# A change to a kernel

A Trainium2 kernel in raw Bass. Each change is traced through the code before it is run; then its result is given, and at the end why.

## The inputs

From the reference program:

~~~python
kernel_name = 'mk_xattn_ffn_d1_seqx_r4_6466b8'
~~~

The reference program's inputs, by name, type and shape:

~~~text
x: float32 [16, 128, 512]
ctx_2048: float32 [16, 128, 512]
L0_xattn_Wq: float32 [512, 512]
L0_xattn_Wk: float32 [128, 512]
L0_xattn_Wv: float32 [128, 512]
L0_xattn_Wfc: float32 [512, 512]
L0_xattn_bfc: float32 [512]
L0_ffn_w_gating: float32 [2, 512, 2048]
L0_ffn_w_linear: float32 [2048, 512]
~~~

## The kernel

This version passes the check below. Parts that the changes do not touch are left out, as marked.

~~~python
from contextlib import ExitStack
import concourse.bass as bass
from concourse import mybir
F32 = mybir.dt.float32
F32R = mybir.dt.float32r
F16 = mybir.dt.float16
BF16 = mybir.dt.bfloat16
FP8 = mybir.dt.float8e4
ALU = mybir.AluOpType
ACT = mybir.ActivationFunctionType
AX_X = mybir.AxisListType.X
AX_XY = mybir.AxisListType.XY
P = 128
D = 512
KT = D // P
BATCHES = 16
SEQ = 128
NB = 2
TOK = NB * SEQ
NP = BATCHES // NB
RING = 4 * NB
HEADS, GROUPS, HD = 32, 8, 16
HPG = HEADS // GROUPS
PAIRS = GROUPS // 2
HIDDEN = 2048
HT = HIDDEN // P
# ... lines 27 to 29 left out
TILES = NB * GROUPS
LAG = 3
PBUF = LAG + 1
# ... lines 33 to 36 left out
USES = HEADS // UHEADS
SUMS = NB * USES
CHUNK = 1024
# ... lines 40 to 87 stand in the diff
    seq += [(("S", 0, 0, s), name) for s, name in enumerate(("O0", "O1", "A0", "A1", "G0", "G1", "O0", "O1"))]
    seq += [(("M", 0, 0), "T0")]
    seq += [(("S", 0, 1, s), name) for s, name in enumerate(("A0", "A1", "G0", "G1", "A0", "A1", "G0", "G1"))]
# ... lines 91 to 100 left out
    at, last, in_front = {}, {}, {}
    for key, name in seq:
        at[key] = name
# ... lines 104 to 107 left out
def xattn_ffn_kernel(nc, x_d, ctx_d, w_d, bfc_d, out_d):
    ctx = ExitStack()
    with ctx:
        def sb(name, shape, dt):
            return ctx.enter_context(nc.sbuf_tensor(name, shape, dt))
# ... lines 113 to 115 left out
        wv = sb("wv", [P, KT, 2, P], F32R)
# ... lines 117 to 122 stand in the diff
        ident8 = sb("ident8", [P, P], FP8)
# ... lines 124 to 128 left out
        xr = sb("xr", [P, RING, D], F32)
# ... lines 130 to 135 left out
        with nc.sbuf_tensor("raw", [P, PAIRS, CHUNK], F32) as raw:
            pass
        qs = sb("qs", [P, PAIRS, HPG, TOK], F32R)
        ks = sb("ks", [P, 2, PAIRS, 2, TOK], F32R)
        vt = sb("vt", [P, 2, NB, GROUPS, VW], BF16)
# ... lines 141 to 148 stand in the diff
        mneg = sb("mneg", [P, NB, P], F32R)
        mrow = sb("mrow", [32, NB, P], F32R)
# ... lines 151 to 164 stand in the diff
        rstd1 = sb("rstd1", [P, NB], F32)
        bn2 = sb("bn2", [P, NB, 6], F32)
        mv2 = sb("mv2", [P, NB, 2], F32)
        var2 = sb("var2", [P, NB], F32)
        rstd2 = sb("rstd2", [P, NB], F32)
        bank = [ctx.enter_context(nc.psum_tensor(f"bank{i}", [P, D], F32)) for i in range(8)]
        A, T, O, G = bank[0:2], bank[2:4], bank[4:6], bank[6:8]
        bank_named = {f"{name}{n}": pair[n] for name, pair in (("A", A), ("T", T), ("O", O), ("G", G)) for n in range(2)}
        up_bank = [(G[0], G[1]), (O[0], O[1])]
        x_in = [sem(f"x_in{r}") for r in range(RING)]
        c_in = sem("c_in")
        w_in = {name: sem(f"w_in_{name}") for name in dict.fromkeys(W_PLACE)}
# ... lines 177 to 194 left out
        s_done, max_ok, mT_done, mrow_ok = sem("s_done"), sem("max_ok"), sem("mT_done"), sem("mrow_ok")
        st_done, p32_ok, phi_ok, plo_ok = sem("st_done"), sem("p32_ok"), sem("phi_ok"), sem("plo_ok")
        pv_done, orec_ok, osum_ok, ao_ok = sem("pv_done"), sem("orec_ok"), sem("osum_ok"), sem("ao_ok")
        aoT_done, aoT_hi, aoT_lo, fc_done = sem("aoT_done"), sem("aoT_hi"), sem("aoT_lo"), sem("fc_done")
        x1_ok, stat2, mv2_ok, var2_ok, rstd2_ok, xn2_ok, x2T_done, x2T_ok = (
            sem("x1_ok"), sem("stat2"), sem("mv2_ok"), sem("var2_ok"), sem("rstd2_ok"), sem("xn2_ok"),
            sem("x2T_done"), sem("x2T_ok"))
        gate_done, ff_done, ff_ok, gelu_ok, prod_ok, act_ok = (
            sem("gate_done"), sem("ff_done"), sem("ff_ok"), sem("gelu_ok"), sem("prod_ok"), sem("act_ok"))
        lin_done, out_ok = sem("lin_done"), sem("out_ok")
        def tok(i):
            return slice(i * SEQ, (i + 1) * SEQ)
        def chunk_place(c):
# ... lines 208 to 215 stand in the diff
            if c < W_LIN:
                return wgate8[:, c - W_GATE, :, :, :].rearrange("p k a n -> p (k a n)")
            h = 2 * (c - W_LIN)
# ... lines 219 to 221 left out
        def chunk_free(c):
            if c < W_GATE:
                return w_lo[c], W_PARTS[c]
            return (w_cast, W_CLAMPED.index(c) + 1) if c in W_CLAMPED else (w_conv, W_DVE.index(c) + 1)
        def last_of(name):
            return max(c for c in range(CHUNKS) if W_PLACE[c] == name)
# ... lines 228 to 243 left out
            return bank_named[BANK_AT[key]]
# ... lines 245 to 251 stand in the diff
            return cx[:, part, :, :]
# ... lines 253 to 259 stand in the diff
        @block.sync
        def _(sp):
            def load_chunk(c):
                before = [e for e in range(c) if W_PLACE[e] == W_PLACE[c]]
                if before:
                    sp.wait_ge(*chunk_free(before[-1]))
                sp.dma_start(chunk_place(c), w_d[c]).then_inc(chunk_in(c)[0], 16)
            def load_x(q):
                for b in (NB * q, NB * q + 1):
                    r = b % RING
                    if b >= RING:
                        sp.wait_ge(stored[r], 16 * (b // RING))
                    elif f"x{r - r % 2}" in W_PLACE:
                        sp.wait_ge(*chunk_free(last_of(f"x{r - r % 2}")))
                    sp.dma_start(xr[:, r, :], x_d[b]).then_inc(x_in[r], 16)
# ... lines 275 to 278 left out
            def mask_k(q):
                sp.wait_ge(k_hi, 2 * (q + 1))
                sp.wait_ge(s_done, TILES * q)
                for hp in range(PAIRS):
                    rows = slice(32 * hp, 32 * hp + 32)
                    sp.dma_start(kmask[rows, hp, :, :].bitcast(F32), khl[rows, 0, :, :].bitcast(F32)).then_inc(k_masked, 16)
# ... lines 285 to 292 left out
            def stack_q(q, hp):
# ... lines 294 to 300 left out
                for slot, part in enumerate((0, 1, 0)):
                    sp.dma_start(qs[32 * slot:32 * slot + 32, hp, :, :].bitcast(F32),
                                 cq[32 * hp:32 * hp + 32, part, :, :].bitcast(F32)).then_inc(q_stacked[hp], 16)
# ... lines 304 to 309 left out
            def store(b):
                sp.wait_ge(out_ok, b + 1)
                sp.dma_start(out_d[b], xr[:, b % RING, :]).then_inc(stored[b % RING], 16)
            load_ctx(0)
            load_chunk(W_KV)
            load_x(0)
# ... lines 316 to 372 stand in the diff
        @block.tensor
        def _(pe):
            def three(out, a, b, first, last):
# ... lines 376 to 381 left out
            def project_k(q, lo, hi):
                if lo == 0:
                    if q == 0:
                        pe.wait_ge(*chunk_free(W_KV))
                    pe.wait_ge(c_lo, 2 * (q + 1))
                    take_bank("K", q)
                for k in range(lo, hi):
                    mm = three(bank_of("K", q)[:, 0:TOK], [wk[:, p, k, :] for p in range(2)],
# ... lines 390 to 410 left out
            def project_q(q, j, lo, hi):
# ... lines 412 to 420 left out
                for k in range(lo, hi):
                    mm = three(out, [wq[:, p, k, j * P:(j + 1) * P] for p in range(2)],
                               [project_source(q, p)[:, k, :] for p in range(2)], k == 0, k == KT - 1)
                if j % 2 and hi == KT:
                    mm.then_inc(q_done, 1)
            def scores(q, i, s):
                j, half = divmod(s, 2)
                if i == 0 and s == 0:
                    pe.wait_ge(*((k_masked, 16 * PAIRS * q) if q else (k_masked_first, 1)))
                if i == 0 and s % SBANKS in (0, SBANKS // 2):
# ... lines 431 to 437 stand in the diff
                    take_bank("S", q, i, s)
                pe.matmul(bank_of("S", q, i, s)[:, :], cq[:, 0, j, tok(i)], kmask[:, 2 * half:2 * half + 2, :, tok(i)],
                          start=True, stop=True).then_inc(s_done, 1)
            def turn_max(q, i):
# ... lines 442 to 451 stand in the diff
                if g == 0:
# ... lines 453 to 457 left out
                if i == 0 and g % 2 == 0:
# ... lines 459 to 471 stand in the diff
            def weigh_values(p, n):
                i, g = divmod(n, GROUPS)
                m = n // 2
                if n == 0:
                    pe.wait_ge(v_ok, p + 1)
# ... lines 477 to 485 stand in the diff
                    out = O[m % 2][:, c:c + VW]
                    pe.matmul(out, plo[:, (TILES * p + n) % PBUF, j * SEQ:(j + 1) * SEQ], vt[:, p % 2, i, g, :],
                              start=True, stop=False)
                    mm = pe.matmul(out, phi[:, (TILES * p + n) % PBUF, j * SEQ:(j + 1) * SEQ], vt[:, p % 2, i, g, :],
                                   start=False, stop=True)
                mm.then_inc(pv_done, 1)
            def turn_out(b):
                p = b // NB
                if b == BATCHES - 1:
                    pe.wait_ge(x2T_ok, b)
                elif not chain_in_e(b):
# ... lines 497 to 504 stand in the diff
                mm.then_inc(aoT_done, 1)
            def project_out(b, lo, hi):
                if lo == 0:
                    if b == 0:
                        pe.wait_ge(*chunk_free(W_FC))
                        pe.wait_ge(*chunk_free(W_FC + 1))
                    if b == BATCHES - 1:
                        pe.wait_ge(x1_ok, b)
                    elif not chain_in_e(b):
                        pe.wait_ge(phi_ok, TILES * (b // NB + 1))
                        if b // NB + 1 < NP:
                            pe.wait_ge(max_ok, early_done(b // NB + 1, "T1"))
                    pe.wait_ge(aoT_lo, b + 1)
                for k in range(lo, hi):
                    mm = three(chain_banks(b)[1][:, :], [aoT[:, h, k, :] for h in range(2)],
                               [wfc[:, h, k, :] for h in range(2)], k == 0, k == KT - 1)
                if hi == KT:
                    mm.then_inc(fc_done, 1)
            def turn_x2(b):
                if b == 0:
                    pe.wait_ge(ident8_ok, 1)
                if chain_in_e(b):
# ... lines 527 to 575 stand in the diff
                for half in range(2):
                    if n == S_K[half]:
                        project_k(q, 2 * half, 2 * half + 2)
# ... lines 579 to 581 left out
                for i in range(NB):
                    if n == S_X[i]:
# ... lines 584 to 590 stand in the diff
            for i in range(NB):
# ... lines 592 to 600 left out
            turn_max(0, 0)
# ... lines 602 to 615 stand in the diff
                    for at, b in downs:
                        if at <= n < at + GROUPS:
                            down(b, 2 * (n - at), 2 * (n - at) + 2)
                    if q < NP:
                        prepare(q, n)
# ... lines 621 to 666 stand in the diff
                act.wait_ge(*chunk_in(c))
# ... lines 668 to 670 left out
            def square_hi(c, w, h):
# ... lines 672 to 677 stand in the diff
                    act.wait_ge(c_in, 16 * (q + 1))
                    if q == 1:
                        act.wait_ge(v_done, 1)
                    elif q:
                        act.wait_ge(q_done, 2 * q)
                act.copy(cx[:, 0, 2 * h:2 * h + 2, :], cin[:, 2 * h:2 * h + 2, :]).then_inc(c_hi, 1)
# ... lines 684 to 714 left out
            def max_rows(q, i):
                act.wait_ge(mT_done, NB * q + i + 1)
                if q:
                    act.wait_ge(m_stacked[i], 16 * MAX_ROWS * q)
# ... lines 719 to 728 stand in the diff
                act.activation(p32[:, e % P32BUF, :], T[n % 2][:, :], ACT.Exp, scale=QUARTER).then_inc(p32_ok, 1)
                if e >= PBUF:
                    act.wait_ge(pv_done, e - PBUF + 1)
                act.activation(phi[:, e % PBUF, :], T[n % 2][:, :], ACT.Exp, scale=QUARTER).then_inc(phi_ok, 1)
            def out_hi(b):
                act.wait_ge(aoT_done, b + 1)
                if b:
                    act.wait_ge(fc_done, b)
# ... lines 737 to 745 stand in the diff
                if u >= 2:
                    act.wait_ge(prod_ok, u - 1)
                act.activation(gate[:, u % 2, :], up_bank[u % 2][0][:, :], ACT.Gelu_apprx_tanh).then_inc(gelu_ok, 1)
            def ff_out(u):
                act.wait_ge(ff_done, u + 1)
                act.copy(ff[:, u % 2, :], up_bank[u % 2][1][:, :]).then_inc(ff_ok, 1)
# ... lines 752 to 755 left out
            def select_rows(b):
                if b == 0:
                    act.wait_ge(consts, 1)
                sel = max_sel[SROWS:P, :, 0:1].rearrange("p (o a) n -> p o a n", o=1)
                act.copy(ks[SROWS:P, b, :, :, :], sel.broadcast_to([P - SROWS, PAIRS, 2, TOK])).then_inc(sel_in, 1)
# ... lines 761 to 777 left out
            half = KT * P
# ... lines 779 to 788 left out
            square_hi(W_Q + 1, wq, 1)
            for i in range(NB):
# ... lines 791 to 825 stand in the diff
# ... lines 826 to 833 left out
# ... lines 834 to 865 stand in the diff
# ... lines 866 to 949 left out
            def residual(b):
# ... lines 951 to 954 left out
                dve.tensor_tensor(x1, x1, chain_banks(b)[1][:, :], ALU.add).then_inc(x1_ok, 1)
# ... lines 956 to 958 left out
                dve.bn_aggr(mv2[:, i, :], bn2[:, i, :]).then_inc(mv2_ok, 1)
                dve.wait_ge(mv2_ok, b + 1)
                dve.tensor_scalar(var2[:, i:i + 1], mv2[:, i, 1:2], EPS, None, ALU.add).then_inc(var2_ok, 1)
# ... lines 962 to 981 stand in the diff
                dve.wait_ge(lin_done, b + 1)
                dve.tensor_tensor(x1, x1, lin_bank(b)[:, :], ALU.add).then_inc(out_ok, 1)
            half = KT * P
# ... lines 985 to 1005 left out
            for s in range(SBANKS):
# ... lines 1007 to 1032 stand in the diff
                            norm_stats(q)
# ... lines 1034 to 1037 left out
                        for i in range(NB):
                            if n == S_NORM + 2:
                                norm_apply(q, i)
# ... lines 1041 to 1068 stand in the diff
                            maxima(q, *divmod(s, SBANKS))
# ... lines 1070 to 1086 stand in the diff
                pool.wait_ge(var1_ok, q + 1)
                pool.tensor_tensor(rstd1[:, :], var1[:, :], half_neg[:, :], ALU.pow).then_inc(rstd1_ok, 1)
            def norm2_rstd(b):
                i = b % NB
                pool.wait_ge(var2_ok, b + 1)
                pool.tensor_tensor(rstd2[:, i:i + 1], var2[:, i:i + 1], half_neg[:, 0:1], ALU.pow).then_inc(rstd2_ok, 1)
# ... lines 1093 to 1119 left out
            def square_low(c, w, h):
                rows = slice(2 * h, 2 * h + 2)
                weight_low(c, w[:, 1, rows, :], chunk_place(c).rearrange("p (k n) -> p k n", k=2), w[:, 0, rows, :])
            def chunk_clamp(c):
                pool.wait_ge(*chunk_in(c))
                pool.tensor_scalar(chunk_place(c), chunk_place(c), FP8_MAX, -FP8_MAX, ALU.min, ALU.max).then_inc(w_clamp, 1)
# ... lines 1126 to 1139 left out
            half = KT * P
# ... lines 1141 to 1144 left out
                add_bias(0, i)
# ... lines 1146 to 1160 stand in the diff
                    if q < NP:
                        if n == S_NORM:
                            norm_rstd(q)
                        if n == S_V[1] + 2:
# ... lines 1165 to 1179 stand in the diff
            norm2_rstd(BATCHES - 1)
def kernel(**inputs):
# ... lines 1182 to 1191 left out
    wfc = host("L0_xattn_Wfc").T.reshape(KT, P, D).transpose(1, 0, 2)
    gate = host("L0_ffn_w_gating").reshape(2, KT, P, HT, P).transpose(3, 2, 1, 0, 4)
# ... lines 1194 to 1209 left out
~~~

## The check

Each version is built for the chip and then run in the instruction-level simulator with its race detector on. The run must end, and the outputs must be finite and agree with the reference within bounds. A version can fail by a data race, a semaphore race, a deadlock, NaN or inf, wrong values, a read of memory that it has not written, or a refusal by the build. The simulator fills memory that was never written with NaN and refuses most reads of bytes that still belong to an earlier tile. The race detector takes semaphore waits and drains, with what follows from them, as order. Queue order serves between TensorE's matmuls and transposes, except in the row-tile case below; on another engine it does not order a compute instruction's write after an earlier compute instruction's read, whatever the distance. It also counts as data races, when nothing orders them, two engines on one PSUM bank and 32-partition quadrant, reads included; two matmuls from different row tiles of one tiling mode into one bank and quadrant; and two Pool instructions in which different Q7 cores both read or both write the same 16 partitions, the cores being counted from each operand's start partition. A wait on an engine's compute instruction covers its earlier compute instructions. Most reads of SBUF or PSUM bytes last written under another tensor's name are refused, padding included.

## Change 1, to the kernel above

~~~diff
--- before.py
+++ after.py
@@ -40,48 +40,41 @@
 MAX_ROWS = 2
 SROWS = 96
 SBANKS = 2 * HPG
-UH = 4
-UPB = HT // UH
+UH = 2
+UNITS = HT // UH
 W_KV, W_Q, W_FC, W_GATE, W_LIN = 0, 1, 3, 5, 5 + HT
 CHUNKS = W_LIN + HT // 2
 STAGES = 3
-W_PLACE = ["q0", "q1", "q2", "st0", "st1", "p0", "p1", "st2", "x4", "x6", "g0", "g1"]
-W_AHEAD, W_FREE = 2, len(W_PLACE)
-W_PLACE += ["st0", "st1", "st2", "x4", "x6", "g0", "g1", "st0", "st1"]
-W_PLACE += [("st2", "x6", "st0", "st1")[n % 4] for n in range(CHUNKS - W_LIN)]
-W_DVE = [8, 10, 12, 14, 16, 18, 20] + list(range(W_LIN, CHUNKS, 2))
+W_PLACE = ["q0", "q1", "q2", "st0", "st1", "st2", "x4", "x6", "l0", "g0", "g1", "l1"]
+W_FREE = len(W_PLACE)
+W_PLACE += ["st0", "st1", "st2", "l0", "g0", "g1", "st0", "st1", "l1"]
+W_PLACE += [("st0", "st1", "st2")[n % 3] for n in range(CHUNKS - W_LIN)]
+W_DVE = [6, 8, 9, 10, 17, 18, 19, 20]
 W_CLAMPED = [c for c in range(W_GATE, CHUNKS) if c not in W_DVE]
-CLAMP_SLOTS = ((2, 5, 8, 10, 12, 14, 16), (3, 5, 8, 11))
-DVE_SLOTS = ((3, 5, 7, 9, 11, 13, 15), (3, 5, 8, 11))
+CLAMP_SLOTS = ((2, 5), ())
+DVE_SLOTS = ((3, 6, 11, 14), (4, 7, 12, 15))
+CLAMPS_UP = (tuple(range(6)), tuple(range(8)))
+W_LOADS = (((), range(12, 16), range(16, 18), range(18, 21)), ((), range(21, 23), range(23, 27), range(27, CHUNKS)))
 W_PARTS = (2, 1, 1, 1, 1)
 SLOTS = TILES + LAG + 1
 S_MAX = 3
 S_K, S_V, S_X = (0, 1), (2, 3), (5, 6)
-S_Q = {True: tuple(range(7, 15)), False: tuple(range(8, 16))}
-M_UNIT, M_UNIT_0 = 5 / 8, 2
-S_EARLY = {True: {16: 1, 17: 1, 18: 2}, False: {15: 1, 16: 1, 17: 1, 18: 2}}
-M_EARLY = {True: {17: 1, 18: 1}, False: {16: 1, 17: 1, 18: 1}}
-EARLY_BANK = {True: ("T0", "T1"), False: ("G1", "T0", "T1")}
+S_Q = tuple(range(8, 16))
+M_UNIT = 5
+S_EARLY = {15: 1, 16: 1, 17: 1, 18: 2}
+M_EARLY = {16: 1, 17: 1, 18: 1}
+EARLY_BANK = ("G1", "T0", "T1")
 BIAS_SLOT = (5, 8)
 S_NORM = 0
+FC_SLOT = (8, 12)
 LAST_TURN2 = 14
-CHAIN_E = {True: dict(turn=13, project=(14, 14, 15, 15), residual=16, rstd=16, norm=16, turn2=18),
-           False: dict(turn=0, project=(4, 5, 6, 7), residual=8, rstd=8, norm=9, turn2=11)}
-def up_batches(p):
-    if p < 0:
-        return []
-    got = [b for b in (NB * p - 1, NB * p) if b >= 0]
-    return got + [NB * p + 1] if p == NP - 1 else got
+CHAIN_E = dict(turn=0, project=(4, 5, 6, 7), residual=8, rstd=8, norm=9, turn2=11)
 def down_slots(p):
-    got = up_batches(p - 1)
-    return list(zip((0, GROUPS + 1) if len(got) > 1 else (GROUPS + 1,), got))
-def units_through(p):
-    return UPB * sum(len(up_batches(r)) for r in range(p + 1))
+    return [(0, NB * (p - 2)), (GROUPS + 1, NB * (p - 2) + 1)] if p >= 2 else []
 def chain_in_e(b):
-    return b == 0 or (b % NB == 1 and b < BATCHES - 1)
+    return b % NB == 1 and b < BATCHES - 1
 def early_bank(q, i, s):
-    names = EARLY_BANK[q == 1]
-    return names[s] if q and i == 0 and s < len(names) else None
+    return EARLY_BANK[s] if q and i == 0 and s < len(EARLY_BANK) else None
 def bank_sequence():
     seq = [(("X", 0, 0), "G0"), (("X", 0, 1), "G1"), (("K", 0), "A0"), (("V", 0), "A1"),
            (("Q", 0, 0), "T0"), (("Q", 0, 1), "T1")]
@@ -117,6 +110,8 @@
         wq = sb("wq", [P, 2, KT, D], F32R)
         wfc = sb("wfc", [P, 2, KT, D], F32R)
         wgate8 = sb("wgate8", [P, HT, KT, 2, P], FP8)
+        with nc.sbuf_tensor("raw_l", [P, 2, CHUNK], F32) as raw_l:
+            pass
         wlin8 = sb("wlin8", [P, HT, D], FP8)
         bias = sb("bias", [P, D], F32)
         ident = sb("ident", [P, P], F32)
@@ -141,8 +136,6 @@
         vhalf = sb("vhalf", [P, NB, P], F32)
         vsum = sb("vsum", [P, NB, P], F32)
         vrest = sb("vrest", [P, NB, P], F32)
-        with nc.sbuf_tensor("raw_p", [P, 3, CHUNK], F32) as raw_p:
-            pass
         p32 = sb("p32", [P, P32BUF, HPG * SEQ], F32)
         phi = sb("phi", [P, PBUF, HPG * SEQ], F16)
         plo = sb("plo", [P, PBUF, HPG * SEQ], F16)
@@ -151,14 +144,14 @@
         osum = sb("osum", [P, 2, P], F32)
         ao = sb("ao", [P, NB, D], F32)
         aoT = sb("aoT", [P, 2, KT, P], F32R)
-        xn2 = sb("xn2", [P, NB, D], FP8)
-        x2T = sb("x2T", [P, NB, KT, P], FP8)
+        xn2 = sb("xn2", [P, D], FP8)
+        x2T = sb("x2T", [P, 2 * NB, KT, P], FP8)
         with nc.sbuf_tensor("raw_g", [P, 2, CHUNK], F32) as raw_g:
             pass
-        gate = sb("gate", [P, 2, UH * SEQ], BF16)
-        ff = sb("ff", [P, 2, UH * SEQ], BF16)
-        prod = sb("prod", [P, 2, UH * SEQ], BF16)
-        act8 = sb("act8", [P, NB, HT, SEQ], FP8)
+        gate = sb("gate", [P, 2, UH * TOK], BF16)
+        ff = sb("ff", [P, 2, UH * TOK], BF16)
+        prod = sb("prod", [P, 2, UH * TOK], BF16)
+        act8 = sb("act8", [P, HT, NB, SEQ], FP8)
         bn1 = sb("bn1", [P, NB, 6], F32)
         mv1 = sb("mv1", [P, NB, 2], F32)
         var1 = sb("var1", [P, NB], F32)
@@ -208,8 +201,8 @@
             name = W_PLACE[c]
             if name[0] == "s":
                 return stage[:, int(name[2]), :]
-            if name[0] in "qpg":
-                return {"q": raw, "p": raw_p, "g": raw_g}[name[0]][:, int(name[1]), :]
+            if name[0] in "qlg":
+                return {"q": raw, "l": raw_l, "g": raw_g}[name[0]][:, int(name[1]), :]
             r = int(name[1])
             return xr[:, r:r + 2, :].rearrange("p b n -> p (b n)")
         def chunk_fp8(c):
@@ -245,7 +238,7 @@
         def m_bank(q, i):
             return T[1] if q and i == 0 else bank_of("M", q, i)
         def early_done(q, name):
-            return TILES * q + EARLY_BANK[q == 1].index(name) + 1
+            return TILES * q + EARLY_BANK.index(name) + 1
         def project_source(q, part):
             if q == 0:
                 return ks[:, 1, :, :, :].rearrange("p (u h) a n -> p u (h a) n", u=2)[:, part, :, :]
@@ -253,7 +246,7 @@
         def chain_banks(b):
             return (G[1], G[1], G[1]) if chain_in_e(b) else (T[0], T[1], T[0])
         def lin_bank(b):
-            if b >= BATCHES - 3:
+            if b >= BATCHES - 2 * NB:
                 return A[b % 2]
             return G[0]
         block = ctx.enter_context(nc.Block())
@@ -316,57 +309,47 @@
             for c in range(W_Q, W_FC):
                 load_chunk(c)
             sp.dma_start(bias[:, :], bfc_d.partition_broadcast(P)).then_inc(b_in, 16)
-            for c in range(W_FC, W_GATE):
-                load_chunk(c)
             load_x(1)
             load_ctx(1)
-            for c in range(W_GATE, W_GATE + W_AHEAD):
+            for c in range(W_FC, W_FC + 3):
                 load_chunk(c)
             for hp in range(PAIRS):
                 stack_k(0, hp)
             stack_q(0, PAIRS - 2)
             stack_max(0, 0)
             stack_q(0, PAIRS - 1)
-            for c in range(W_GATE + W_AHEAD, W_FREE):
+            for c in range(W_FC + 3, W_FREE):
                 load_chunk(c)
             for p in range(NP):
                 q = p + 1
-                downs = up_batches(p - 1)
+                downs = down_slots(p)
                 stack_max(p, 1)
-                if p == 1:
-                    for c in range(W_LIN + 4, CHUNKS):
+                if q < NP:
+                    mask_k(q)
+                    for c in W_LOADS[p][0] if p < 2 else ():
                         load_chunk(c)
-                if q < NP:
-                    if p == 0:
-                        for c in range(W_FREE, W_FREE + 5):
-                            load_chunk(c)
-                    mask_k(q)
-                    if p == 0:
-                        for c in range(W_FREE + 5, W_LIN):
-                            load_chunk(c)
                     for hp in range(PAIRS):
                         stack_k(q, hp)
                     if q + 1 < NP:
                         load_ctx(q + 1)
-                    if p == 0:
-                        load_chunk(W_LIN)
-                for b in downs[:1]:
+                    for c in W_LOADS[p][1] if p < 2 else ():
+                        load_chunk(c)
+                for at, b in downs[:1]:
                     store(b)
-                if p and q + 1 < NP:
-                    load_x(q + 1)
                 if q < NP:
                     for hp in range(PAIRS):
                         stack_q(q, hp)
-                for b in downs[1:]:
+                for at, b in downs[1:]:
                     store(b)
-                if p == 0:
-                    for c in range(W_LIN + 1, W_LIN + 4):
-                        load_chunk(c)
+                if q + 1 < NP:
+                    load_x(q + 1)
+                for c in W_LOADS[p][2] if p < 2 else ():
+                    load_chunk(c)
                 if q < NP:
                     stack_max(q, 0)
-                if p == 0:
-                    load_x(2)
-            for b in up_batches(NP - 1):
+                for c in W_LOADS[p][3] if p < 2 else ():
+                    load_chunk(c)
+            for b in range(BATCHES - 2 * NB, BATCHES):
                 store(b)
             for r in range(RING):
                 sp.wait_ge(stored[r], 16 * (BATCHES // RING))
@@ -431,7 +414,7 @@
                     pe.wait_ge(q_hi, 2 * q + j // 2 + 1)
                 name = early_bank(q, i, s)
                 if name == "G1":
-                    pe.wait_ge(x2T_ok, NB * (q - 1))
+                    pe.wait_ge(*((x2T_ok, NB * (q - 1)) if q >= 2 else (max_ok, TILES)))
                 elif name:
                     pe.wait_ge(phi_ok, TILES * q - 1 + int(name[1]))
                 else:
@@ -442,10 +425,8 @@
                 pe.wait_ge(max_ok, TILES * q + SBANKS * (i + 1))
                 if i or q == 0:
                     take_bank("M", q, i)
-                elif q >= 2:
+                else:
                     pe.wait_ge(x1_ok, NB * (q - 1) + 1)
-                elif q:
-                    pe.wait_ge(phi_ok, TILES * q)
                 pe.transpose(m_bank(q, i)[:, 0:P], mneg[:, i, :].bitcast(F32), ident[:, :]).then_inc(mT_done, 1)
             def scores_t(p, n):
                 i, g = divmod(n, GROUPS)
@@ -459,13 +440,11 @@
                     pe.wait_ge(q_stacked[g // 2], 16 * 3 * (p + 1))
                 if n >= 2:
                     pe.wait_ge(phi_ok, TILES * p + n - 1)
-                elif p >= 2:
+                elif p:
                     if n == 0:
                         pe.wait_ge(x2T_ok, NB * (p - 1) + 1)
                     else:
                         pe.wait_ge(x1_ok, NB * (p - 1) + 1)
-                elif p == 1:
-                    pe.wait_ge(phi_ok, TILES * p - 1 + n)
                 rows = slice(0, SROWS + MAX_ROWS)
                 pe.matmul(T[n % 2][:, :], ks[rows, p % 2, g // 2, g % 2, tok(i)], qs[rows, g // 2, :, tok(i)],
                           start=True, stop=True).then_inc(st_done, 1)
@@ -477,9 +456,11 @@
                 if n % 2 == 0:
                     if m >= 2:
                         pe.wait_ge(ao_ok, SUMS * p + m - 1)
+                    elif p >= 2:
+                        pe.wait_ge(gelu_ok, UNITS * (p - 1))
+                        pe.wait_ge(ff_ok, UNITS * (p - 1))
                     elif p:
-                        pe.wait_ge(gelu_ok, units_through(p - 1))
-                        pe.wait_ge(ff_ok, units_through(p - 1))
+                        pe.wait_ge(ao_ok, SUMS * p - 1 + m)
                 pe.wait_ge(plo_ok, TILES * p + n + 1)
                 for j in range(HPG):
                     c = (HPG * (n % 2) + j) * VW
@@ -497,8 +478,10 @@
                     pe.wait_ge(phi_ok, TILES * (p + 1) - 1)
                     if p + 1 < NP:
                         pe.wait_ge(max_ok, early_done(p + 1, "T0"))
-                elif b:
-                    pe.wait_ge(ff_ok, units_through(p) - 1)
+                elif b == 1:
+                    pe.wait_ge(max_ok, early_done(1, "G1"))
+                else:
+                    pe.wait_ge(ff_ok, UNITS * p - 1)
                 pe.wait_ge(ao_ok, USES * (b + 1))
                 for k in range(KT):
                     mm = pe.transpose(chain_banks(b)[0][:, k * P:(k + 1) * P], ao[:, b % NB, k * P:(k + 1) * P], ident[:, :])
@@ -527,49 +510,49 @@
                     pe.wait_ge(x1_ok, b + 1)
                 pe.wait_ge(xn2_ok, b + 1)
                 for k in range(KT):
-                    mm = pe.matmul(chain_banks(b)[2][:, k * P:(k + 1) * P], xn2[:, b % NB, k * P:(k + 1) * P], ident8[:, :],
+                    mm = pe.matmul(chain_banks(b)[2][:, k * P:(k + 1) * P], xn2[:, k * P:(k + 1) * P], ident8[:, :],
                                    start=True, stop=True)
                 mm.then_inc(x2T_done, 1)
-            def up(p, k, part):
-                b, v = up_batches(p)[k // UPB], k % UPB
-                u = UPB * b + v
+            def up(r, v, part):
+                u = UNITS * r + v
                 out = up_bank[u % 2][part]
                 if part == 0:
-                    if b == 0:
+                    if r == 0:
                         for c in range(W_GATE + UH * v, W_GATE + UH * (v + 1)):
                             pe.wait_ge(*chunk_free(c))
                     if v == 0:
-                        pe.wait_ge(x2T_ok, b + 1)
-                if k >= 2:
+                        pe.wait_ge(x2T_ok, NB * (r + 1))
+                if v >= 2 or r == NP - 1:
                     pe.wait_ge(ff_ok if part else gelu_ok, u - 1)
-                elif k == 1:
-                    pe.wait_ge(ao_ok, SUMS * (p + 1) - 1 + part)
-                elif p:
-                    pe.wait_ge(out_ok, up_batches(p - 1)[-1] + 1)
-                    if part and p + 1 < NP:
-                        pe.wait_ge(max_ok, early_done(p + 1, "G1"))
+                elif v == 1:
+                    pe.wait_ge(ao_ok, SUMS * (r + 2) - 1 + part)
+                else:
+                    if r and not part:
+                        pe.wait_ge(out_ok, NB * r)
+                    if part and r + 2 < NP:
+                        pe.wait_ge(max_ok, early_done(r + 2, "G1"))
+                pair = slice(NB * (r % 2), NB * (r % 2) + NB)
                 for h in range(UH):
                     for kk in range(KT):
-                        mm = pe.matmul(out[:, h * SEQ:(h + 1) * SEQ], wgate8[:, UH * v + h, kk, part, :], x2T[:, b % NB, kk, :],
+                        mm = pe.matmul(out[:, h * TOK:(h + 1) * TOK], wgate8[:, UH * v + h, kk, part, :], x2T[:, pair, kk, :],
                                        start=kk == 0, stop=kk == KT - 1)
                 mm.then_inc(ff_done if part else gate_done, 1)
             def down(b, lo, hi):
                 if lo == 0:
-                    pe.wait_ge(act_ok, UPB * (b + 1))
-                    if b == BATCHES - 1:
+                    pe.wait_ge(act_ok, UNITS * (b // NB + 1))
+                    if b >= BATCHES - NB:
                         pe.wait_ge(out_ok, b - 1)
-                    elif b >= BATCHES - 3:
+                    elif b >= BATCHES - 2 * NB:
                         pe.wait_ge(mrow_ok, BATCHES)
+                    elif b % NB:
+                        pe.wait_ge(out_ok, b)
                     else:
-                        if b % NB or b == 0:
-                            pe.wait_ge(gelu_ok, units_through((b + 1) // NB) - 1)
-                        else:
-                            pe.wait_ge(out_ok, b)
+                        pe.wait_ge(gelu_ok, UNITS * (b // NB + 1) - 1)
                 if b == 0:
                     for c in range(W_LIN + lo // 2, W_LIN + (hi + 1) // 2):
                         pe.wait_ge(*chunk_free(c))
                 for h in range(lo, hi):
-                    mm = pe.matmul(lin_bank(b)[:, :], act8[:, b % NB, h, :], wlin8[:, h, :], start=h == 0, stop=h == HT - 1)
+                    mm = pe.matmul(lin_bank(b)[:, :], act8[:, h, b % NB, :], wlin8[:, h, :], start=h == 0, stop=h == HT - 1)
                 if hi == HT:
                     mm.then_inc(lin_done, 1)
             def prepare(q, n):
@@ -584,7 +567,7 @@
                         turn_x(q, i)
                 for j in range(HPG):
                     for half in range(2):
-                        if n == S_Q[q == 1][2 * j + half]:
+                        if n == S_Q[2 * j + half]:
                             project_q(q, j, 2 * half, 2 * half + 2)
             project_k(0, 0, KT)
             project_v(0, 0)
@@ -602,14 +585,14 @@
             for s in range(SBANKS):
                 scores(0, 1, s)
             for p in range(NP):
-                first, q = p == 0, p + 1
+                q = p + 1
                 downs = down_slots(p)
-                chain, c_b = CHAIN_E[first], max(0, NB * p - 1)
+                chain, c_b = CHAIN_E if p else {}, NB * p - 1
                 early = 0
                 for n in range(SLOTS):
                     if n < TILES:
                         scores_t(p, n)
-                    if n == chain["turn"]:
+                    if n == chain.get("turn"):
                         turn_out(c_b)
                     if n >= LAG and n - LAG < TILES:
                         weigh_values(p, n - LAG)
@@ -621,46 +604,47 @@
                     if n == S_MAX:
                         turn_max(p, 1)
                     for k in range(KT):
-                        if n == chain["project"][k]:
+                        if n == chain.get("project", {k: -1})[k]:
                             project_out(c_b, k, k + 1)
-                    if n == (chain["turn2"] if q < NP else LAST_TURN2):
+                    if n == (chain.get("turn2") if q < NP else LAST_TURN2):
                         turn_x2(c_b)
                     if q < NP:
-                        for s in range(early, early + S_EARLY[first].get(n, 0)):
+                        for s in range(early, early + S_EARLY.get(n, 0)):
                             scores(q, 0, s)
-                        early += S_EARLY[first].get(n, 0)
-                ups = len(up_batches(p)) * UPB
+                        early += S_EARLY.get(n, 0)
                 c_b = NB * p
-                per = TILES // ups if q < NP else 0
-                for k in range(ups):
-                    if p and k == 0:
+                per = TILES // UNITS
+                for k in range(UNITS):
+                    if k == 0:
                         turn_out(c_b)
                     if p == NP - 1 and k == 4:
                         turn_out(c_b + 1)
-                    if p and q < NP and k == int(M_UNIT * ups):
+                    if q < NP and k == M_UNIT:
                         turn_max(q, 0)
-                    up(p, k, 0)
-                    if p and k == 1:
+                    if p:
+                        up(p - 1, k, 0)
+                    if k == 1:
                         project_out(c_b, 0, KT)
-                    if p and k == 3:
+                    if k == 3:
                         turn_x2(c_b)
                     for s in range(per * k, per * k + per):
-                        if s % per == per // 2:
-                            up(p, k, 1)
-                        if s >= early:
+                        if p and s % per == per // 2:
+                            up(p - 1, k, 1)
+                        if q < NP and s >= early:
                             scores(q, *divmod(s, SBANKS))
-                    if first and k == M_UNIT_0:
-                        turn_max(q, 0)
-                    if not per:
-                        up(p, k, 1)
                     if p == NP - 1:
                         if k == 4:
                             project_out(c_b + 1, 0, KT)
                         if k == 7:
                             turn_x2(c_b + 1)
-                            down(c_b - 1, 0, HT)
-            down(BATCHES - 2, 0, HT)
-            down(BATCHES - 1, 0, HT)
+            for k in range(UNITS):
+                for part in range(2):
+                    up(NP - 1, k, part)
+                if k == 1:
+                    for b in range(BATCHES - 2 * NB, BATCHES - NB):
+                        down(b, 0, HT)
+            for b in range(BATCHES - NB, BATCHES):
+                down(b, 0, HT)
         @block.scalar
         def _(act):
             def weight_hi(c, pairs):
@@ -672,6 +656,9 @@
                 weight_hi(c, [(w[:, 0, 2 * h:2 * h + 2, :], chunk_place(c).rearrange("p (k n) -> p k n", k=2))])
             def chunk_cast(c):
                 act.wait_ge(w_clamp, W_CLAMPED.index(c) + 1)
+                if c == W_LIN:
+                    for name in ("l0", "l1"):
+                        act.wait_ge(*chunk_free(last_of(name)))
                 act.activation(chunk_fp8(c), chunk_place(c), ACT.Copy, saturate=False).then_inc(w_cast, 1)
             def context_hi(q, h):
                 if h == 0:
@@ -719,10 +706,6 @@
                 act.copy(mrow[:, i, :], m_bank(q, i)[0:32, 0:P]).then_inc(mrow_ok, 1)
             def weights(p, n):
                 e = TILES * p + n
-                if e == 0:
-                    for c in range(CHUNKS):
-                        if W_PLACE[c][0] == "p":
-                            act.wait_ge(*chunk_free(c))
                 act.wait_ge(st_done, e + 1)
                 if e >= P32BUF:
                     act.wait_ge(plo_ok, e - P32BUF + 1)
@@ -737,9 +720,9 @@
                 act.copy(aoT[:, 0, :, :], chain_banks(b)[0][:, :].rearrange("p (k n) -> p k n", k=KT)).then_inc(aoT_hi, 1)
             def x2_out(b):
                 act.wait_ge(x2T_done, b + 1)
-                if b >= NB:
-                    act.wait_ge(ff_done, UPB * (b - 1))
-                act.activation(x2T[:, b % NB, :, :], chain_banks(b)[2][:, :].rearrange("p (k n) -> p k n", k=KT), ACT.Copy,
+                if b >= 2 * NB:
+                    act.wait_ge(ff_done, UNITS * (b // NB - 1))
+                act.activation(x2T[:, b % (2 * NB), :, :], chain_banks(b)[2][:, :].rearrange("p (k n) -> p k n", k=KT), ACT.Copy,
                                saturate=False).then_inc(x2T_ok, 1)
             def gate_out(u):
                 act.wait_ge(gate_done, u + 1)
@@ -791,35 +774,35 @@
                 xT_high(0, i)
             mask_first()
             values_half(0)
-            square_hi(W_FC, wfc, 0)
             values_hi(0)
             queries_hi(0, 0)
             values_mid(0)
-            square_hi(W_FC + 1, wfc, 1)
             queries_hi(0, 1)
             for h in range(2):
                 context_hi(1, h)
             stack_first(0)
             max_rows(0, 0)
             stack_first(1)
-            for c in W_CLAMPED[0:W_AHEAD]:
-                chunk_cast(c)
-            clamped = list(W_CLAMPED[W_AHEAD:])
+            clamped = list(W_CLAMPED)
             for p in range(NP):
-                first, q = p == 0, p + 1
-                chain, c_b = CHAIN_E[first], max(0, NB * p - 1)
+                q = p + 1
+                chain, c_b = CHAIN_E if p else {}, NB * p - 1
                 for n in range(SLOTS):
                     if n < TILES:
                         weights(p, n)
                     if n == S_MAX:
                         max_rows(p, 1)
-                    if first and n == SLOTS - 2:
-                        select_rows(1)
+                    if p == 0:
+                        if n == SLOTS - 2:
+                            select_rows(1)
+                        for h in range(2):
+                            if n == FC_SLOT[h]:
+                                square_hi(W_FC + h, wfc, h)
                     if p < 2 and n - 2 in CLAMP_SLOTS[p]:
                         chunk_cast(clamped.pop(0))
-                    if n == chain["turn"]:
+                    if n == chain.get("turn"):
                         out_hi(c_b)
-                    if n == (chain["turn2"] if q < NP else LAST_TURN2):
+                    if n == (chain.get("turn2") if q < NP else LAST_TURN2):
                         x2_out(c_b)
                     if q < NP:
                         if n == S_K[1]:
@@ -834,32 +817,36 @@
                         if n == S_V[1] + 3:
                             values_mid(q)
                         for h in range(2):
-                            if n == S_Q[first][4 * h + 3]:
+                            if n == S_Q[4 * h + 3]:
                                 queries_hi(q, h)
-                    if n == TILES - 1:
+                    if p and n == TILES - 1:
                         gelu_table()
-                ups = len(up_batches(p)) * UPB
                 c_b = NB * p
-                for k in range(ups):
-                    u = UPB * up_batches(p)[0] + k
-                    if p and k == 0:
+                for k in range(UNITS):
+                    u = UNITS * (p - 1) + k
+                    if k == 0:
                         out_hi(c_b)
                     if p == NP - 1 and k == 4:
                         out_hi(c_b + 1)
-                    if p and q < NP and k == int(M_UNIT * ups):
+                    if q < NP and k == M_UNIT:
                         max_rows(q, 0)
-                    gate_out(u)
-                    if p and k == 3:
+                    if p:
+                        gate_out(u)
+                    if k == 3:
                         x2_out(c_b)
-                    ff_out(u)
-                    if first and k == M_UNIT_0:
-                        max_rows(q, 0)
+                    if p:
+                        ff_out(u)
+                    if p < 2 and k in CLAMPS_UP[p]:
+                        chunk_cast(clamped.pop(0))
                     if p == NP - 1 and k == 7:
                         x2_out(c_b + 1)
-                    if q + 1 < NP and k in (ups - 3, ups - 2):
-                        context_hi(q + 1, k - ups + 3)
-                if q < NP:
+                    if q + 1 < NP and k in (UNITS - 3, UNITS - 2):
+                        context_hi(q + 1, k - UNITS + 3)
+                if p and q < NP:
                     exp_table()
+            for u in range(UNITS * (NP - 1), UNITS * NP):
+                gate_out(u)
+                ff_out(u)
         @block.vector
         def _(dve):
             def low(dst, src, high):
@@ -962,20 +949,20 @@
             def norm2_apply(b):
                 i = b % NB
                 dve.wait_ge(rstd2_ok, b + 1)
-                if b >= NB:
-                    dve.wait_ge(x2T_done, b - 1)
-                dve.tensor_scalar(xn2[:, i, :], xr[:, b % RING, :], mv2[:, i, 0:1], rstd2[:, i:i + 1],
+                if b:
+                    dve.wait_ge(x2T_done, b)
+                dve.tensor_scalar(xn2[:, :], xr[:, b % RING, :], mv2[:, i, 0:1], rstd2[:, i:i + 1],
                                   ALU.subtract, ALU.mult, saturate=False).then_inc(xn2_ok, 1)
             def product(u):
                 dve.wait_ge(gelu_ok, u + 1)
                 dve.wait_ge(ff_ok, u + 1)
                 dve.tensor_tensor(prod[:, u % 2, :], gate[:, u % 2, :], ff[:, u % 2, :], ALU.mult).then_inc(prod_ok, 1)
             def act_fp8(u):
-                b, v = divmod(u, UPB)
-                if b >= NB and v == 0:
-                    dve.wait_ge(lin_done, b - 1)
+                r, v = divmod(u, UNITS)
+                if r and v == 0:
+                    dve.wait_ge(lin_done, NB * r)
                 dve.wait_ge(prod_ok, u + 1)
-                dve.tensor_scalar(act8[:, b % NB, UH * v:UH * (v + 1), :].rearrange("p h n -> p (h n)"), prod[:, u % 2, :],
+                dve.tensor_scalar(act8[:, UH * v:UH * (v + 1), :, :].rearrange("p h b n -> p (h b n)"), prod[:, u % 2, :],
                                   FP8_MAX, -FP8_MAX, ALU.min, ALU.max, saturate=False).then_inc(act_ok, 1)
             def finish(b):
                 x1 = xr[:, b % RING, :]
@@ -1007,26 +994,26 @@
                 maxima(0, 1, s)
             late = list(W_DVE)
             for p in range(NP):
-                first, q = p == 0, p + 1
-                chain, c_b = CHAIN_E[first], max(0, NB * p - 1)
+                q = p + 1
+                chain, c_b = CHAIN_E if p else {}, NB * p - 1
                 downs = down_slots(p)
                 early = 0
                 for n in range(SLOTS + 1):
                     m, odd = divmod(n - LAG - 1, 2)
                     if q < NP and n < SLOTS:
-                        for s in range(early, early + M_EARLY[first].get(n, 0)):
+                        for s in range(early, early + M_EARLY.get(n, 0)):
                             maxima(q, 0, s)
-                        early += M_EARLY[first].get(n, 0)
+                        early += M_EARLY.get(n, 0)
                     for at, b in downs:
                         if n == at + GROUPS:
                             finish(b)
                     if odd and 0 <= m < SUMS:
                         sums(p, m)
-                    if n == chain["turn"] + 1:
+                    if n == chain.get("turn", -2) + 1:
                         out_lo(c_b)
-                    if n == chain["residual"]:
+                    if n == chain.get("residual"):
                         residual(c_b)
-                    if n == chain["norm"] + 1:
+                    if n == chain.get("norm", -2) + 1:
                         norm2_apply(c_b)
                     if q < NP:
                         if n == S_NORM:
@@ -1041,28 +1028,27 @@
                             if n == S_X[i] + 1:
                                 xT_low(q, i)
                         for h in range(2):
-                            if n == S_Q[first][4 * h + 3] + 1:
+                            if n == S_Q[4 * h + 3] + 1:
                                 queries_lo(q, h)
                     if odd and 0 <= m < SUMS:
                         divide(p, m)
                     if p < 2 and n in DVE_SLOTS[p]:
                         chunk(late.pop(0))
-                ups = len(up_batches(p)) * UPB
-                u0, c_b = UPB * up_batches(p)[0], NB * p
-                per = TILES // ups if q < NP else 0
-                for k in range(ups):
-                    if p and k == 0:
+                u0, c_b = UNITS * (p - 1), NB * p
+                per = TILES // UNITS if q < NP else 0
+                for k in range(UNITS):
+                    if k == 0:
                         out_lo(c_b)
                     if q < NP and k == 0:
-                        for s in range(early, sum(S_EARLY[first].values())):
+                        for s in range(early, sum(S_EARLY.values())):
                             maxima(q, 0, s)
-                        early = sum(S_EARLY[first].values())
-                    if p and k == 2:
+                        early = sum(S_EARLY.values())
+                    if k == 2:
                         norm2_apply(c_b)
                     if p == NP - 1 and k == 5:
                         out_lo(c_b + 1)
                     for s in range(per * k, per * k + per):
-                        if s % per == per // 2 and k:
+                        if p and s % per == per // 2 and k:
                             product(u0 + k - 1)
                             act_fp8(u0 + k - 1)
                         if s >= early:
@@ -1070,17 +1056,22 @@
                     if not per and k:
                         product(u0 + k - 1)
                         act_fp8(u0 + k - 1)
-                    if p and k == 1:
+                    if k == 1:
                         residual(c_b)
                     if p == NP - 1 and k == 6:
                         residual(c_b + 1)
                         norm2_apply(c_b + 1)
-                    if p == NP - 1 and k == 8:
-                        finish(BATCHES - 3)
-                product(u0 + ups - 1)
-                act_fp8(u0 + ups - 1)
-            finish(BATCHES - 2)
-            finish(BATCHES - 1)
+                if p:
+                    product(u0 + UNITS - 1)
+                    act_fp8(u0 + UNITS - 1)
+            for u in range(UNITS * (NP - 1), UNITS * NP):
+                product(u)
+                act_fp8(u)
+                if u == UNITS * (NP - 1) + 2:
+                    for b in range(BATCHES - 2 * NB, BATCHES - NB):
+                        finish(b)
+            for b in range(BATCHES - NB, BATCHES):
+                finish(b)
         @block.gpsimd
         def _(pool):
             def norm_rstd(q):
@@ -1146,15 +1137,11 @@
             values_rest(0)
             values_low(0)
             for h in range(2):
-                square_low(W_FC + h, wfc, h)
-            for c in W_CLAMPED[0:W_AHEAD]:
-                chunk_clamp(c)
-            for h in range(2):
                 context_lo(1, h)
-            clamped = list(W_CLAMPED[W_AHEAD:])
+            clamped = list(W_CLAMPED)
             for p in range(NP):
-                first, q = p == 0, p + 1
-                chain, c_b = CHAIN_E[first], max(0, NB * p - 1)
+                q = p + 1
+                chain, c_b = CHAIN_E if p else {}, NB * p - 1
                 for n in range(SLOTS):
                     if n < TILES:
                         weights_lo(p, n)
@@ -1165,15 +1152,22 @@
                             values_rest(q)
                         if n == S_V[1] + 4:
                             values_low(q)
+                    if p == 0:
+                        for h in range(2):
+                            if n == FC_SLOT[h] + 1:
+                                square_low(W_FC + h, wfc, h)
                     if p < 2 and n in CLAMP_SLOTS[p]:
                         chunk_clamp(clamped.pop(0))
                     for i in range(NB):
                         if p and n == BIAS_SLOT[i]:
                             add_bias(p, i)
-                    if n == chain["rstd"]:
+                    if n == chain.get("rstd"):
                         norm2_rstd(c_b)
-                if p:
-                    norm2_rstd(NB * p)
+                for k in range(UNITS):
+                    if k == 1:
+                        norm2_rstd(NB * p)
+                    if p < 2 and k in CLAMPS_UP[p]:
+                        chunk_clamp(clamped.pop(0))
                 if q + 1 < NP:
                     for h in range(2):
                         context_lo(q + 1, h)
~~~

### Trace

1. The hunks in order.
 - Constants: UH 4→2, UNITS=8. W_PLACE drops p0/p1 for l0/l1, and W_DVE, slots and W_LOADS are redrawn. One EARLY_BANK and one CHAIN_E remain; down_slots serves pair p-2.
 - Buffers: raw_l over wlin8, raw_p removed, xn2 single, x2T 2·NB slots, gate/ff/prod width UH·TOK, act8 [HT, NB, SEQ].
 - SP: chunk loads, stores and load_x reordered.
 - PE: guards for G1, T, O and lin banks; up works per pair; tail loop.
 - ACT, DVE, Pool: casts, W_FC squares, ups one iteration later, tails.

2. Sizes. gate is 2·512·2 = 2 KiB, as before; ff and prod match. act8 is 16·2·128 = 4096 bytes, as before. x2T gains 1024 bytes and xn2 loses 512. raw_l is 8192 bytes and wlin8 is 8192, so the overlay fits exactly. raw_p only overlaid later tensors. Net growth is 512 bytes; the full total cannot be formed from the printed lines.

3. Chunk partition. Clamped chunks are 5, 7, 11–16 and 21–28: sixteen. CLAMP_SLOTS and CLAMPS_UP give 2+6 at p=0 and 0+8 at p=1: sixteen. W_DVE has eight, at four slots per iteration. All are consumed.

4. Could SP block itself? At p=0, chunks 12 and 13 wait for w_lo of chunks 3 and 4 (Pool n=9, 13). Chunk 14 waits on cast 5, 15 on DVE slot 6, 16 on slot 11, 17 on slot 14. None of those needs a later SP command: stack_q(1) and stack_max(1,0) feed p=1. load_x(2) needs chunk 6, done at DVE slot 3. Chunks 18–20 need casts 12, 13 and 11 at k=1, 2, 0. At p=1, chunks 21 and 22 need DVE slots 7 and 12; 24–26 need casts 21–23 at k=0..2, before stack_max(2,0), which needs ACT k=5; 27 and 28 need casts at k=3, 4. No cycle.

5. Is wlin8 written while raw_l is still read? Last l0 is chunk 15 (cast), last l1 is 20 (DVE). `if c == W_LIN:` waits chunk_free of both. w_conv=8 covers chunk 8's DVE read; w_cast for 15 covers ACT's reads of 11 and 15, and those followed Pool's clamps. All lin chunks are cast by ACT after 21. Closed.

6. Does gate/ff/prod/act8 overwrite raw_g early? g0 ends with 16 (ACT cast p=0 k=5), g1 with 17 (DVE p=1 slot 4). gate_out(0) waits gate_done, and up(0,0,0) waits `pe.wait_ge(x2T_ok, NB * (r + 1))`=2. That needs norm2_apply(1) at DVE n=10, after slot 4. DVE's prod write waits gelu_ok, which follows the same chain. Ordered.

7. Early scores for q=1. G1 waits max_ok≥16, so all q=0 maxima are finished. T0 and T1 wait phi_ok 15 and 16. turn_out(0) waits phi_ok≥15 and max_ok≥18 before T[0]; project_out(0) waits 16 and 19 before T[1]. DVE issues those maxima at n=16, 17, 18. turn_max(1,0) on T[1] waits x1_ok≥1, from residual(0) at k=1; the turn is at k=5. scores_t(1,0) waits x2T_ok 1 and scores_t(1,1) x1_ok 1. Bank readers are covered.

8. Chain at p=1, b=1: turn_out waits max_ok≥17 (G1 free). For b=3, ff_ok≥7 covers u=6, the last on G[1]. The next early G1 waits x2T_ok 2. Empty CHAIN_E at p=0 gives None, -2+1 or `{k: -1}[k]`, none of which matches an n≥0.

9. O and G for the ups. weigh_values(1, ·) waits ao_ok SUMS-1+m; for p≥2, UNITS·(p-1) units of gelu and ff. up v=1 at p=r+1 waits ao_ok SUMS·(r+2)-1+part, exactly that iteration's last uses. up v=0 waits out_ok 2r for G[0] and early_done(r+2) for G[1]. At r=6 the latter is absent, but x2T_ok 14 covers chain batch 13's G[1] readers.

10. Pair shapes. `x2T[:, pair, kk, :]` is 2×128 = 256 columns; two h fill 512 fp32, one bank. The second h's start clears the bank's bits, but by the Trainium skill's PSUM page data stays, and the first group is already complete. Output order (h, b, n) matches act8 and `act8[:, h, b % NB, :]`.

11. x2T reuse: b=4 waits ff_done≥8, all pair 0 reads. act8 reuse: r=1 v=0 waits lin_done≥2, done in p=2's downs. prod reuse: act_fp8(u-1) waits prod_ok u, later on the queue than act_fp8(u-2), so product(u) cannot overtake that read. xn2 reuse waits x2T_done b.

12. xr ring: load_x(4) at p=2 needs store(0) and store(1), both queued before it; out_ok comes from DVE n=8 and 17. Live pairs stay within four.

13. W_FC at p=0: ACT n=8, 12 and Pool n=9, 13 precede project_out(0) at k=1. Pool k=1 norm2_rstd(0) waits residual(0), which needs only fc_done beside Pool's earlier add_bias(0, 0); DVE norm2_apply(0) at k=2 follows. Weight_hi and weight_low bodies are left out.

14. Iteration p=7: out_hi(15) at ACT k=4 precedes gate_out. project_out(15) at PE k=4 needs DVE out_lo at k=5, which needs that out_hi and follows product(3). residual(15) and norm2_apply(15) at k=6 follow product(5), which needs up k=5, issued after project_out. Pool's last rstd is free. No cycle.

15. Tail: up u=56, 57 wait gelu/ff 55, 56. down(12) waits act_ok 56 and mrow_ok 16, then lin_done 14 releases act_fp8(56). finish(12), finish(13) come after u=58, releasing down(14) at out_ok 13 and down(15) at 14. Is A[0] read before reuse? out_ok 13 is finish(12). The stores run through 12–15, so stored reaches 32 on every ring slot.

16. Weighing. No fault found in the printed lines. The riskiest access is wlin8 written over raw_l, closed by the two chunk_free waits at W_LIN; next is gate over raw_g, ordered through x2T_ok≥2. Left-out parts (bank sequence, take_bank, gelu_table) and the 512 bytes leave residual doubt. The forecast is a pass.

Verdict before the run: it passes the check (chance of passing: 80 in 100).

### Result

The version passed the check.

## Why change 1 passed

A near version failed with a data race:

~~~text
RaceCondition: Single-core race (core 0)
WRITE(raw_g) without proper synchronization with prior op WRITE(raw_a) that updates w_in_a0 to 16, but this WRITE only waited on w_in_a0 >= 0. Both are SDMA packets (numbered per (queue, engine) ring, over the whole run, in the order their producers registered them): prior is packets on HWDGE queue of SP (qSPDynamicHW) engines 0,1,2,3,4,5,6,7,8,9,10,11,12,13,14,15 (#35 on engine 0); current is packets on HWDGE queue of SP (qSPDynamicHW) engines 0,1,2,3,4,5,6,7,8,9,10,11,12,13,14,15 (#37 on engine 0): same ring (engine 0), but no packet from #35 up to (not including) #37 carries DMB or WB, and  [cut]
[cut]
~~~

From that version to this one (the hunks that bear on the fault; one other is left out):

~~~diff
--- before.py
+++ after.py
@@ -46,7 +46,7 @@
 CHUNKS = W_LIN + HT // 2
 STAGES = 3
-W_PLACE = ["q0", "q1", "q2", "st0", "st1", "st2", "x4", "x6", "a0", "g0", "g1"]
+W_PLACE = ["q0", "q1", "q2", "st0", "st1", "st2", "x4", "x6", "l0", "g0", "g1", "l1"]
 W_FREE = len(W_PLACE)
-W_PLACE += ["st0", "st1", "st2", "a0", "g0", "g1", "st0", "st1", "st2", "a0"]
+W_PLACE += ["st0", "st1", "st2", "l0", "g0", "g1", "st0", "st1", "l1"]
 W_PLACE += [("st0", "st1", "st2")[n % 3] for n in range(CHUNKS - W_LIN)]
 W_DVE = [6, 8, 9, 10, 17, 18, 19, 20]
@@ -111,4 +111,6 @@
         wfc = sb("wfc", [P, 2, KT, D], F32R)
         wgate8 = sb("wgate8", [P, HT, KT, 2, P], FP8)
+        with nc.sbuf_tensor("raw_l", [P, 2, CHUNK], F32) as raw_l:
+            pass
         wlin8 = sb("wlin8", [P, HT, D], FP8)
         bias = sb("bias", [P, D], F32)
@@ -150,6 +152,4 @@
         ff = sb("ff", [P, 2, UH * TOK], BF16)
         prod = sb("prod", [P, 2, UH * TOK], BF16)
-        with nc.sbuf_tensor("raw_a", [P, 1, CHUNK], F32) as raw_a:
-            pass
         act8 = sb("act8", [P, HT, NB, SEQ], FP8)
         bn1 = sb("bn1", [P, NB, 6], F32)
@@ -202,6 +202,6 @@
             if name[0] == "s":
                 return stage[:, int(name[2]), :]
-            if name[0] in "qag":
-                return {"q": raw, "a": raw_a, "g": raw_g}[name[0]][:, int(name[1]), :]
+            if name[0] in "qlg":
+                return {"q": raw, "l": raw_l, "g": raw_g}[name[0]][:, int(name[1]), :]
             r = int(name[1])
             return xr[:, r:r + 2, :].rearrange("p b n -> p (b n)")
@@ -657,4 +657,7 @@
             def chunk_cast(c):
                 act.wait_ge(w_clamp, W_CLAMPED.index(c) + 1)
+                if c == W_LIN:
+                    for name in ("l0", "l1"):
+                        act.wait_ge(*chunk_free(last_of(name)))
                 act.activation(chunk_fp8(c), chunk_place(c), ACT.Copy, saturate=False).then_inc(w_cast, 1)
             def context_hi(q, h):
~~~

The riskiest point is raw loads landing on bytes that other tensors own. `raw_g` is 2·1024·4 = 8192 bytes, but `gate`, `ff` and `prod` hold 2048 bytes each, 6144 together. So `g1` covers `prod` and the first 2048 bytes of what follows.

In the near version `raw_a` was declared right there, after `prod`. The printed sizes put its first 2048 bytes under `g1`. The loads ran `a0`, `g0`, `g1`, which fits packets #35 and #37 of the message. The loader waits only for an earlier chunk of the same place name, so `g1` did not wait for `a0`. The message shows w_in_a0 >= 0 and no barrier. The Trainium skill's DMA page likewise says that two DMAs through one engine are not ordered.

Here `raw_l` is 8192 bytes and overlays `wlin8`, 16·512 = 8192, so it meets no other staging buffer. The new alias is closed in `chunk_cast`: at `c == W_LIN`, ACT waits `chunk_free(last_of(name))` for `l0` (chunk 15) and `l1` (chunk 20) before writing `wlin8`.

`g1` still reaches `act8`, but `act8` is first written only after the last staged read. Chunk 17 is read by DVE at p=1, slot 4. The first `act_fp8` comes after `up`'s `x2T_ok` wait of 2, which follows `norm2_apply(1)` at slot 10.

On a chip. No chip run of this version is shown, and a pass in the simulator leaves that open.

The trace in hindsight. The forecast was right. Step 5 decided it: `l0` ends at chunk 15, `l1` at chunk 20, and the cast of chunk 21 waits for both. Step 6 closed the other alias by asking about `act8` as well as `gate`, `ff` and `prod`, through the `x2T_ok` wait of 2. The size behind that, 8192 against 6144 bytes, was not written out. Steps 7 and 13 leaned partly on left-out bodies (`take_bank`, `weight_hi`, `weight_low`, and the unprinted lines of `residual` behind "needs only fc_done"). The result settles the doubts of step 16 for the simulator: the bank sequence and the 512 added bytes.

To carry over. When a change stages raw loads under several names over later tensors, add up in bytes what each overlay covers: a per-name wait does not order loads whose overlays share bytes. For a new overlay, find the wait that puts the owner's first write after the last staged read.
